# A change to a kernel

A Trainium2 kernel in raw Bass. Each change is traced through the code before it is run; then its result is given, and at the end why.

## The inputs

From the reference program:

~~~python
kernel_name = 'mk_prb_d1_jaxref_r8_2b400a'
_drawn_inputs = setup_inputs
def setup_inputs(seed: int=0):
    np.random.seed(seed)
    _w = jnp.asarray
    def _L0_attn_setup():
        import jax, jax.numpy as jnp
        import numpy as np
        B, S, D, H, F = (4, 1024, 128, 16, 64)
        DK = D // H
        EPS = 1e-06
        def _heads(x, W, b):
            y = jnp.einsum('bsd,de->bse', x, W) + b
            return y.reshape(x.shape[0], x.shape[1], H, DK).transpose(0, 2, 1, 3)
        key = jax.random.key(seed)
        ks = jax.random.split(key, 6)
        scale = 1.0 / np.sqrt(D)
        x = jax.random.normal(ks[0], (B, S, D), dtype=jnp.float32)
        Wq = jax.random.normal(ks[1], (D, D), dtype=jnp.float32) * scale
        Wk = jax.random.normal(ks[2], (D, D), dtype=jnp.float32) * scale
        Wv = jax.random.normal(ks[3], (D, D), dtype=jnp.float32) * scale
        Wo = jax.random.normal(ks[4], (D, D), dtype=jnp.float32) * scale
        rw = jax.random.normal(ks[5], (H, DK, F), dtype=jnp.float32) / np.sqrt(DK)
        zb = jnp.zeros((D,), dtype=jnp.float32)
        return {'x': x, 'Wq': Wq, 'bq': zb, 'Wk': Wk, 'bk': zb, 'Wv': Wv, 'bv': zb, 'Wo': Wo, 'bo': zb, 'rw': rw}
    _L0_attn_in = _L0_attn_setup()
    def _L0_ffn_setup():
        import jax, jax.numpy as jnp
        import numpy as np
        E, H, I = (8, 128, 512)
        B, S = (4, 256)
        key = jax.random.key(seed)
        k0, k1, k2, k3 = jax.random.split(key, 4)
        s = 0.02
        return {'hidden_states': jax.random.normal(k0, (B, S, H), dtype=jnp.float32), 'w1': jax.random.normal(k1, (E, H, I), dtype=jnp.float32) * s, 'b1': jnp.zeros((E, I), dtype=jnp.float32), 'w2': jax.random.normal(k2, (E, I, H), dtype=jnp.float32) * s, 'b2': jnp.zeros((E, H), dtype=jnp.float32), 'wr': jax.random.normal(k3, (H, E), dtype=jnp.float32) * s, 'br': jnp.zeros((E,), dtype=jnp.float32)}
    _L0_ffn_in = _L0_ffn_setup()
    _d = {'L0_attn_x': _L0_attn_in['x'], 'L0_attn_Wq': _L0_attn_in['Wq'], 'L0_attn_bq': _L0_attn_in['bq'], 'L0_attn_Wk': _L0_attn_in['Wk'], 'L0_attn_bk': _L0_attn_in['bk'], 'L0_attn_Wv': _L0_attn_in['Wv'], 'L0_attn_bv': _L0_attn_in['bv'], 'L0_attn_Wo': _L0_attn_in['Wo'], 'L0_attn_bo': _L0_attn_in['bo'], 'L0_attn_rw': _L0_attn_in['rw'], 'L0_ffn_w1': _L0_ffn_in['w1'], 'L0_ffn_b1': _L0_ffn_in['b1'], 'L0_ffn_w2': _L0_ffn_in['w2'], 'L0_ffn_b2': _L0_ffn_in['b2'], 'L0_ffn_wr': _L0_ffn_in['wr'], 'L0_ffn_br': _L0_ffn_in['br']}
    _x0 = _d['L0_attn_x']
    _d['L0_attn_x'] = jax.random.normal(jax.random.fold_in(jax.random.key(seed), 1), (16, 256, 128), dtype=_x0.dtype)
    del _x0
    return _d
def setup_inputs(seed=0):
    import zlib
    import numpy as np
    out = dict(_drawn_inputs(seed))
    spreads = {'L0_attn_bq': (0.0, 0.8),
     'L0_attn_bk': (0.0, 0.8),
     'L0_attn_bv': (0.0, 0.1),
     'L0_attn_bo': (0.0, 0.1),
     'L0_ffn_b1': (0.0, 0.636),
     'L0_ffn_b2': (0.0, 0.1),
     'L0_ffn_br': (0.0, 0.1)}
    factors = {}
    for name, (base, spread) in spreads.items():
        noise = np.random.default_rng([zlib.crc32(name.encode()), seed]).standard_normal(out[name].shape)
        drawn = base * np.exp(spread * noise) if base else spread * noise
        out[name] = jnp.asarray(drawn.astype(out[name].dtype))
    for name, factor in factors.items():
        out[name] = (out[name] * factor).astype(out[name].dtype)
    return out
~~~

## The kernel

This version passes the check below.

~~~python
from contextlib import ExitStack
import concourse.bass as bass
from concourse import mybir
F32 = mybir.dt.float32
F32R = mybir.dt.float32r
BF16 = mybir.dt.bfloat16
I32 = mybir.dt.int32
ALU = mybir.AluOpType
ACT = mybir.ActivationFunctionType
AX = mybir.AxisListType
P = 128
D = 128
NBATCH, S = 16, 256
K = S // P
TILES = NBATCH * K
ROWS = NBATCH * S
H, DK, F = 16, 8, 64
G = 4
GH = H // G
GD = GH * DK
NC = H * F // P
HD = D // NC
E, I = 8, 512
IB = I // P
SLOTS = TILES + E - 1
XW = D + 2
CB = 2
CT = CB * K
CN = CB * S
CHUNKS = NBATCH // CB
VW = D + E
RT = 8
SLOT_RING = 10
RES_RING = 6
Y_RING = 8
RING = 3
EARLY = 4
COMP = I * E // P
COMP2 = D * E // P
BP = (2 * D + E) // E
CW = COMP + COMP2 + E
LN_EPS = 1e-5
EPS = 1e-6
def build(nc, x, Wq, bq, Wk, bk, Wv, bv, Wo, bo, rw, w1, b1, w2, b2, wr, br, out):
    ctx = ExitStack()
    with ctx:
        def sb(name, shape, dt):
            return ctx.enter_context(nc.sbuf_tensor(name, shape, dt))
        def sem(name):
            return ctx.enter_context(nc.semaphore(name))
        def strided(ap, dims):
            return bass.AP(ap.tensor, ap.offset, [list(ap.ap[0])] + [list(d) for d in dims])
        sorted_x = nc.dram_tensor("sorted_x", [SLOTS * P, XW], F32, kind="Internal").ap()
        resid = nc.dram_tensor("resid", [ROWS, D], F32, kind="Internal").ap()
        ident = sb("ident", [P, P], F32)
        before = sb("before", [P, P], BF16)
        ones_b = sb("ones_b", [P, P], BF16)
        ones_f = sb("ones_f", [P, XW], F32)
        wq_sb = sb("wq_sb", [P, D], F32)
        wk_sb = sb("wk_sb", [P, D], F32)
        wvr_sb = sb("wvr_sb", [P, VW], F32)
        wo_sb = sb("wo_sb", [P, D], F32)
        bq_col = sb("bq_col", [P, 1], F32)
        bk_col = sb("bk_col", [P, 1], F32)
        rw_bd = sb("rw_bd", [P, GH * F], F32)
        head_mask = sb("head_mask", [P, P], F32)
        row_i = sb("row_i", [P, 1], I32)
        bit_i = sb("bit_i", [P, 2], I32)
        bit_f = sb("bit_f", [P, 2], F32)
        den_eps = sb("den_eps", [P, 1], F32)
        ln_eps = sb("ln_eps", [P, 1], F32)
        comp = sb("comp", [P, CW], F32)
        comp_part = [sb(f"comp_part{n}", [P, CW], BF16) for n in range(3)]
        bias_vro = sb("bias_vro", [P, VW + D], BF16)
        bias_vr, bias_o = bias_vro[:, 0:VW], bias_vro[:, VW:VW + D]
        b1_rows = sb("b1_rows", [P, E * I], BF16)
        b2_rows = sb("b2_rows", [P, E * D], BF16)
        w1_hi = sb("w1_hi", [P, E * I], F32R)
        w1_lo = sb("w1_lo", [P, E * I], F32R)
        stage = [sb(f"stage{n}", [P, 2 * I], F32) for n in range(2)]
        x_all = sb("x_all", [P, NBATCH, K * D], F32)
        rows_all = sb("rows_all", [P, TILES, XW], F32)
        w2_sb = rows_all[:, :, :].rearrange("p t w -> p (t w)")[:, 0:E * IB * D]
        xnT = [sb(f"xnT{n}", [P, CN], F32) for n in range(2)]
        q_all = sb("q_all", [P, NBATCH * S], F32)
        k_all = sb("k_all", [P, NBATCH * S], F32)
        v_all = sb("v_all", [P, NBATCH, K * D], F32)
        v_ones = [sb(f"v_ones{n}", [P, K, NC, 2 * HD], F32) for n in range(2)]
        stats = sb("stats", [P, TILES, 6], F32)
        meanvar = sb("meanvar", [P, TILES, 2], F32)
        std = sb("std", [P, TILES], F32)
        rstd = sb("rstd", [P, TILES], F32)
        k_feat = [sb(f"k_feat{n}", [P, G * K * 2, P + 1], F32) for n in range(2)]
        q_feat = [sb(f"q_feat{n}", [P, NC, S], F32) for n in range(2)]
        kv_T = [sb(f"kv_T{n}", [P, 2, P], F32) for n in range(2)]
        kv_sum = [sb(f"kv_sum{n}", [P, 2], F32) for n in range(2)]
        o_bias = [sb(f"o_bias{n}", [P, 2], F32) for n in range(2)]
        ka = [sb(f"ka{n}", [P, 2 * S], F32) for n in range(2)]
        pk = [sb(f"pk{n}", [P, 2, S], F32) for n in range(2)]
        inv_den = sb("inv_den", [P, K * H], F32)
        attn_tok = [sb(f"attn_tok{n}", [P, K, D], F32) for n in range(2)]
        res = [sb(f"res{n}", [P, K * D], F32) for n in range(2)]
        logits = sb("logits", [P, TILES, E], F32)
        top8 = sb("top8", [P, TILES, E], F32)
        is_top = sb("is_top", [P, RT, E], F32)
        rank_i = sb("rank_i", [P, RT, E], I32)
        rank_w = sb("rank_w", [P, RT, E], F32)
        top_w = sb("top_w", [P, RT], F32)
        onehot = sb("onehot", [P, E, TILES], BF16)
        keep = sb("keep", [P, E, TILES], BF16)
        upto = sb("upto", [P, E, TILES], BF16)
        earlier = sb("earlier", [P, E, TILES], BF16)
        cnt_i = sb("cnt_i", [P, E], I32)
        tiles_i = sb("tiles_i", [P, E], I32)
        tiles_f = sb("tiles_f", [P, E], F32)
        tiles_upto = sb("tiles_upto", [P, E], F32)
        first_slot = sb("first_slot", [P, E], F32)
        place_a = sb("place_a", [P, E, TILES], F32)
        place_b = sb("place_b", [P, E, TILES], F32)
        place_f = sb("place_f", [P, TILES], F32)
        place_i = sb("place_i", [P, TILES], I32)
        slot_no_i = sb("slot_no_i", [P, SLOTS], I32)
        slot_no = sb("slot_no", [P, SLOTS], F32)
        passed = sb("passed", [P, SLOTS, E], F32)
        expert_f = sb("expert_f", [P, SLOTS], F32)
        expert_no = sb("expert_no", [P, SLOTS], I32)
        gate_d = sb("gate_d", [P, TILES], F32)
        gate_e = sb("gate_e", [P, TILES], F32)
        gate_s = sb("gate_s", [P, TILES], F32)
        slot_rows = [xnT[u // 3][:, (u % 3) * XW:(u % 3 + 1) * XW] if u < 6 else sb(f"slot_rows{u}", [P, XW], F32)
                     for u in range(SLOT_RING)]
        res_slot = [k_all[:, u * D:(u + 1) * D] for u in range(RES_RING)]
        xsT_hi = [sb(f"xsT_hi{u}", [P, P], F32R) for u in range(RING)]
        xsT_lo = [sb(f"xsT_lo{u}", [P, P], F32R) for u in range(RING)]
        hidden = [q_all[:, u * I:(u + 1) * I] for u in range(RING)]
        hidden_T = [q_all[:, (RING + u) * I:(RING + u + 1) * I] for u in range(RING)]
        y_sb = [k_all[:, (RES_RING + u) * D:(RES_RING + u + 1) * D] for u in range(Y_RING)]
        feat = [ctx.enter_context(nc.psum_tensor(f"feat{n}", [P, 1024], F32)) for n in range(2)]
        kv_ps_t = ctx.enter_context(nc.psum_tensor("kv_bank", [P, 512], F32))
        kt_ps_t = ctx.enter_context(nc.psum_tensor("kt_bank", [P, 512], F32))
        o_ps_t = ctx.enter_context(nc.psum_tensor("o_bank", [P, 512], F32))
        w_ps_t = ctx.enter_context(nc.psum_tensor("w_bank", [P, 512], F32))
        xnT_bank = [kv_ps_t[:, :], kt_ps_t[:, :]]
        q_bank = [feat[n][:, 0:CN] for n in range(2)]
        k_bank = [feat[n][:, CN:2 * CN] for n in range(2)]
        v_bank = [t[:, 0:K * VW].rearrange("p (k n) -> p k n", k=K) for t in (o_ps_t, w_ps_t)]
        rank_bank = w_ps_t[:, 0:E * TILES].rearrange("p (e t) -> p e t", e=E)
        count_bank = w_ps_t[:, E * TILES:E * TILES + E]
        kv_bank = kv_ps_t[:, 0:2 * (P + 1)].rearrange("p (a n) -> p a n", a=2)
        o_bank, kt_bank, wo_bank = o_ps_t[:, :], kt_ps_t[:, :], w_ps_t[:, 0:K * D]
        hid_bank = [feat[0][:, 0:I], feat[0][:, I:2 * I]]
        hidT_bank = [feat[1][:, 0:I], feat[1][:, I:2 * I]]
        xsT_bank = kv_ps_t[:, 0:P]
        y_bank = [o_ps_t[:, 0:D], kt_ps_t[:, 0:D]]
        zeroed = sem("zeroed")
        ones_made = sem("ones_made")
        eps_ready = sem("eps_ready")
        consts_ready = sem("consts_ready")
        rank_ready = sem("rank_ready")
        mask_ready = sem("mask_ready")
        bits_ready = sem("bits_ready")
        pool_step = sem("pool_step")
        x_in = [sem(f"x_in{c}") for c in range(CHUNKS)]
        wts_in, comp_in, rw_in = sem("wts_in"), sem("comp_in"), sem("rw_in")
        parts_ready, vro_in, b12_in = sem("parts_ready"), sem("vro_in"), sem("b12_in")
        stage_in = [sem(f"stage_in{n}") for n in range(4)]
        w1_ready, w2_in, filled = sem("w1_ready"), sem("w2_in"), sem("filled")
        stats_ready, mv_ready, std_ready, rstd_ready = sem("stats_ready"), sem("mv_ready"), sem("std_ready"), sem("rstd_ready")
        xn_ready, xn_first = sem("xn_ready"), sem("xn_first")
        xnT_ps, xnT_ready = sem("xnT_ps"), sem("xnT_ready")
        qk_ps, qk_saved = sem("qk_ps"), sem("qk_saved")
        v_ps, v_saved, logits_saved = sem("v_ps"), sem("v_saved"), sem("logits_saved")
        v_spread = sem("v_spread")
        route, spread = sem("route"), sem("spread")
        counted, gate_in, gate_exp, placed, scattered = sem("counted"), sem("gate_in"), sem("gate_exp"), sem("placed"), sem("scattered")
        kf_ps, qf_ps, kv_ps, turn_ps = sem("kf_ps"), sem("qf_ps"), sem("kv_ps"), sem("turn_ps")
        o_ps, pkT_ps, wo_ps = sem("o_ps"), sem("pkT_ps"), sem("wo_ps")
        k_act, k_dve, q_act, q_dve = sem("k_act"), sem("k_dve"), sem("q_act"), sem("q_dve")
        kv_ready, bias_ready, ka_ready, pk_ready = sem("kv_ready"), sem("bias_ready"), sem("ka_ready"), sem("pk_ready")
        inv_ready, tok_ready = sem("inv_ready"), sem("tok_ready")
        r_ready, r_stored = sem("r_ready"), [sem(f"r_stored{n}") for n in range(2)]
        slot_in = [sem(f"slot_in{u}") for u in range(SLOT_RING)]
        res_in = [sem(f"res_in{u}") for u in range(RES_RING)]
        xsT_ps, xs_hi, xs_lo = sem("xsT_ps"), sem("xs_hi"), sem("xs_lo")
        hid_ps, hid_ready = sem("hid_ps"), sem("hid_ready")
        hidT_ps, hidT_ready = sem("hidT_ps"), sem("hidT_ready")
        y_ps, y_gated, y_ready = sem("y_ps"), sem("y_gated"), sem("y_ready")
        y_out = [sem(f"y_out{u}") for u in range(Y_RING)]
        x_b = x.rearrange("b (p k) d -> b p (k d)", k=K)
        res_b = resid.rearrange("(b p k) d -> b p (k d)", p=P, k=K)
        out_rows = out.rearrange("b s d -> (b s) d")
        def due(eng, s, n):
            if n > 0:
                eng.wait_ge(s, n)
        block = ctx.enter_context(nc.Block())
        @block.sync
        def _(sp):
            for c in range(CHUNKS):
                sp.dma_start(x_all[:, CB * c:CB * (c + 1), :],
                             x_b[CB * c:CB * (c + 1)].rearrange("b p n -> p b n")).then_inc(x_in[c], 16)
            sp.wait_ge(parts_ready, 3)
            sp.wait_ge(zeroed, 3)
            for n in range(3):
                sp.dma_start(bias_vro[n:n + 1, :].rearrange("a (p e) -> a p e", e=E),
                             comp_part[n][0:BP, COMP + COMP2:CW]).then_inc(vro_in, 16)
            for h in range(H):
                sp.dma_start(rw_bd[h * DK:(h + 1) * DK, (h % GH) * F:(h % GH + 1) * F], rw[h]).then_inc(rw_in, 16)
            sp.wait_ge(zeroed, 5)
            for n in range(3):
                sp.dma_start(b1_rows[n:n + 1, :].rearrange("a (p e) -> a p e", e=COMP),
                             comp_part[n][:, 0:COMP]).then_inc(b12_in, 16)
                sp.dma_start(b2_rows[n:n + 1, :].rearrange("a (p e) -> a p e", e=COMP2),
                             comp_part[n][:, COMP:COMP + COMP2]).then_inc(b12_in, 16)
            sp.wait_ge(ones_made, 1)
            sp.dma_start(sorted_x.rearrange("(j p) w -> p j w", p=P),
                         strided(ones_f[:, :], [(0, SLOTS), (1, XW)])).then_inc(filled, 16)
            for n in range(2):
                sp.dma_start(stage[n][:, :].rearrange("p (e n) -> p e n", e=2),
                             w1[2 * n:2 * n + 2].rearrange("e p n -> p e n")).then_inc(stage_in[n], 16)
            def store_res(b):
                sp.wait_ge(r_ready, b + 1)
                sp.dma_start(res_b[b], res[b % 2][:, :]).then_inc(r_stored[b % 2], 16)
            def load_slot(j):
                u = j % SLOT_RING
                due(sp, y_out[(j - SLOT_RING) % Y_RING], 16 * ((j - SLOT_RING) // Y_RING + 1))
                sp.dma_start(slot_rows[u][:, :], sorted_x[j * P:(j + 1) * P, :]).then_inc(slot_in[u], 16)
            for b in range(NBATCH - 8):
                store_res(b)
            sp.wait_ge(scattered, 16 * TILES)
            for j in range(2):
                load_slot(j)
            sp.dma_start(w2_sb.rearrange("p (e a d) -> p e a d", e=E, a=IB),
                         w2.rearrange("e (a p) d -> p e a d", p=P)).then_inc(w2_in, 16)
            for j in range(2, SLOT_RING):
                load_slot(j)
            for b in range(NBATCH - 8, NBATCH):
                store_res(b)
            for j in range(SLOT_RING, SLOTS):
                load_slot(j)
        @block.gpsimd
        def _(pool):
            steps = [0]
            def then(ins):
                steps[0] += 1
                ins.then_inc(pool_step, 1)
                pool.wait_ge(pool_step, steps[0])
            pool.memset(ln_eps[:, :], LN_EPS).then_inc(eps_ready, 1)
            then(pool.memset(ident[:, :], 0.0))
            pool.affine_select(out=ident[:, :], in_=ident[:, :], compare_op=ALU.not_equal, fill=1.0, base=0,
                               pattern=[[-1, P]], channel_multiplier=1).then_inc(consts_ready, 1)
            pool.memset(ones_b[:, :], 1.0).then_inc(consts_ready, 1)
            pool.wait_ge(comp_in, 16 * 5)
            then(pool.tensor_copy(comp_part[0][:, :], comp[:, :]))
            then(pool.tensor_tensor(comp[:, :], comp[:, :], comp_part[0][:, :], ALU.subtract))
            then(pool.tensor_copy(comp_part[1][:, :], comp[:, :]))
            then(pool.tensor_tensor(comp[:, :], comp[:, :], comp_part[1][:, :], ALU.subtract))
            pool.tensor_copy(comp_part[2][:, :], comp[:, :]).then_inc(parts_ready, 3)
            def normalise(c, tiles):
                pool.wait_ge(rstd_ready, c + 1)
                for t in tiles:
                    ins = pool.tensor_scalar(rows_all[:, t, 0:D], x_all[:, t // K, (t % K) * D:(t % K + 1) * D],
                                             meanvar[:, t, 0:1], rstd[:, t:t + 1], ALU.subtract, ALU.mult)
                ins.then_inc(xn_ready, 1)
            normalise(0, range(0, 2))
            then(pool.iota(rank_i[:, :, :], [[0, RT], [-1, E]], base=E, channel_multiplier=0))
            pool.tensor_copy(rank_w[:, :, :], rank_i[:, :, :]).then_inc(rank_ready, 1)
            normalise(1, range(CT, 2 * CT))
            pool.memset(ones_f[:, :], 1.0).then_inc(ones_made, 1)
            for c in range(2, CHUNKS):
                normalise(c, range(c * CT, (c + 1) * CT))
            pool.iota(row_i[:, :], [[0, 1]], base=0, channel_multiplier=1).then_inc(mask_ready, 1)
            then(pool.memset(before[:, :], 1.0))
            pool.affine_select(out=before[:, :], in_=before[:, :], compare_op=ALU.is_gt, fill=0.0, base=0,
                               pattern=[[1, P]], channel_multiplier=-1).then_inc(mask_ready, 1)
            then(pool.memset(keep[:, :, :], 1.0))
            pool.memset(keep[:, :, 0:1], 0.0).then_inc(mask_ready, 1)
            for n in range(2):
                pool.memset(k_feat[n][:, :, P:P + 1], EPS).then_inc(mask_ready, 1)
            for n in range(2):
                pool.memset(v_ones[n][:, :, :, HD:2 * HD], 1.0).then_inc(mask_ready, 1)
            then(pool.iota(slot_no_i[:, :], [[1, SLOTS]], base=0, channel_multiplier=0))
            pool.tensor_copy(slot_no[:, :], slot_no_i[:, :]).then_inc(mask_ready, 1)
            pool.iota(rows_all[:, :, D + 1:XW].bitcast(I32), [[K * P, NBATCH], [1, K]], base=0, channel_multiplier=K) \
                .then_inc(mask_ready, 1)
            def split_w1(n):
                c = slice(n * 2 * I, (n + 1) * 2 * I)
                pool.wait_ge(stage_in[n], 16)
                then(pool.tensor_copy(w1_hi[:, c], stage[n % 2][:, :]))
                pool.tensor_tensor(w1_lo[:, c], stage[n % 2][:, :], w1_hi[:, c], ALU.subtract).then_inc(w1_ready, 1)
                if n < 2:
                    pool.wait_ge(w1_ready, n + 1)
                    pool.dma_start(stage[n][:, :].rearrange("p (e n) -> p e n", e=2),
                                   w1[2 * n + 4:2 * n + 6].rearrange("e p n -> p e n")).then_inc(stage_in[n + 2], 16)
            def out_bias(b):
                pool.wait_ge(kv_ready, 2 * (b + 1))
                due(pool, pk_ready, 2 * (b - 1))
                pool.tensor_scalar(o_bias[b % 2][:, :], kv_sum[b % 2][:, :], EPS, den_eps[:, 0:1], ALU.mult, ALU.add) \
                    .then_inc(bias_ready, 1)
            def spread_v(b):
                pool.wait_ge(v_saved, b + 1)
                due(pool, kv_ps, b - 1)
                pool.tensor_copy(v_ones[b % 2][:, :, :, 0:HD].rearrange("p k c d -> p (k c) d"),
                                 v_all[:, b, :].rearrange("p (m d) -> p m d", d=HD)).then_inc(v_spread, 1)
            def scatter(t):
                pool.indirect_dma_start(sorted_x, bass.IndirectOffsetOnAxis(ap=place_i[:, t:t + 1], axis=0),
                                        rows_all[:, t, :], None).then_inc(scattered, 16)
            pool.wait_ge(bits_ready, 1)
            for b in range(2):
                spread_v(b)
            for b in range(NBATCH):
                out_bias(b)
                if b + 2 < NBATCH:
                    spread_v(b + 2)
                if b == 2:
                    pool.wait_ge(placed, 2)
                    pool.wait_ge(filled, 16)
                    pool.wait_ge(mask_ready, 9)
                if 2 <= b < 10:
                    for t in range(4 * (b - 2), 4 * (b - 1)):
                        scatter(t)
                if 10 <= b < 14:
                    split_w1(b - 10)
            def fetch_res(j):
                pool.wait_ge(slot_in[j % SLOT_RING], 16 * (j // SLOT_RING + 1))
                due(pool, y_ready, j - RES_RING + 1)
                pool.indirect_dma_start(res_slot[j % RES_RING], None, resid,
                                        bass.IndirectOffsetOnAxis(ap=slot_rows[j % SLOT_RING][:, D + 1:XW].bitcast(I32), axis=0),
                                        bounds_check=ROWS - 1, oob_is_err=False).then_inc(res_in[j % RES_RING], 16)
            def put(j):
                pool.wait_ge(y_ready, j + 1)
                pool.indirect_dma_start(out_rows, bass.IndirectOffsetOnAxis(ap=slot_rows[j % SLOT_RING][:, D + 1:XW].bitcast(I32), axis=0),
                                        y_sb[j % Y_RING], None, bounds_check=ROWS - 1, oob_is_err=False) \
                    .then_inc(y_out[j % Y_RING], 16)
            for n in range(2):
                pool.wait_ge(r_stored[n], 16 * NBATCH // 2)
            AHEAD = 4
            for j in range(AHEAD):
                fetch_res(j)
            for j in range(SLOTS):
                if j + AHEAD < SLOTS:
                    fetch_res(j + AHEAD)
                put(j)
            for u in range(Y_RING):
                pool.wait_ge(y_out[u], 16 * ((SLOTS - 1 - u) // Y_RING + 1))
        @block.tensor
        def _(pe):
            def turn_rows(c):
                if c == 0:
                    pe.wait_ge(xn_first, 1)
                pe.wait_ge(xn_ready, c + 1)
                due(pe, xnT_ready, c - 1)
                for n in range(CT):
                    ins = pe.transpose(xnT_bank[c % 2][:, n * P:(n + 1) * P], rows_all[:, c * CT + n, 0:D], ident[:, :])
                ins.then_inc(xnT_ps, 1)
            def project(c):
                s = c % 2
                pe.wait_ge(xnT_ready, c + 1)
                due(pe, qk_saved, 2 * c - 2)
                pe.matmul(q_bank[s], wq_sb[:, :], xnT[s][:, :], start=True, stop=True).then_inc(qk_ps, 1)
                pe.matmul(k_bank[s], wk_sb[:, :], xnT[s][:, :], start=True, stop=True).then_inc(qk_ps, 1)
                for h in range(CB):
                    due(pe, logits_saved, 2 * c - 1 + h)
                    for k in range(K):
                        n = K * h + k
                        pe.matmul(v_bank[h][:, k, :], ones_b[:, :], bias_vr, start=True, stop=False)
                        ins = pe.matmul(v_bank[h][:, k, :], xnT[s][:, n * P:(n + 1) * P], wvr_sb[:, :],
                                        start=False, stop=True)
                    ins.then_inc(v_ps, 1)
            pe.wait_ge(consts_ready, 2)
            turn_rows(0)
            pe.wait_ge(wts_in, 16 * 7)
            for c in range(CHUNKS):
                if c + 1 < CHUNKS:
                    turn_rows(c + 1)
                if c == 0:
                    pe.wait_ge(vro_in, 16 * 3)
                project(c)
            def k_features(b):
                s = b % 2
                due(pe, q_act, b)
                due(pe, q_dve, b)
                for k in range(K):
                    for g in range(G):
                        r = slice(GD * g, GD * (g + 1))
                        at = (g % 2) * 512 + k * GH * F
                        ins = pe.matmul(feat[g // 2][:, at:at + GH * F], k_all[r, b * S + k * P:b * S + (k + 1) * P],
                                        rw_bd[r, :], start=True, stop=True)
                ins.then_inc(kf_ps, 1)
            def q_features(b):
                pe.wait_ge(k_act, b + 1)
                pe.wait_ge(k_dve, b + 1)
                for half in range(2):
                    for g in range(G):
                        r = slice(GD * g, GD * (g + 1))
                        at = (g % 2) * 512 + half * S
                        ins = pe.matmul(feat[g // 2][:, at:at + S], rw_bd[r, half * P:(half + 1) * P],
                                        q_all[r, b * S:(b + 1) * S], start=True, stop=True)
                ins.then_inc(qf_ps, 1)
            def key_values(b):
                s = b % 2
                due(pe, kv_ready, 2 * b)
                pe.wait_ge(v_spread, b + 1)
                for par in range(2):
                    for k in range(K):
                        for j in range(G):
                            ins = pe.matmul(kv_bank[GD * j:GD * (j + 1), par, :], v_ones[s][:, k, 2 * j + par, :],
                                            k_feat[s][:, j * 2 * K + k * 2 + par, :], start=(k == 0), stop=(k == K - 1))
                ins.then_inc(kv_ps, 1)
            def turn(i):
                due(pe, ka_ready, i - 1)
                if i <= NBATCH:
                    pe.wait_ge(kv_ready, 2 * i)
                    for par in range(2):
                        ins = pe.transpose(kt_bank[:, par * P:(par + 1) * P], kv_T[(i - 1) % 2][:, par, :], ident[:, :])
                if i >= 3:
                    pe.wait_ge(tok_ready, i - 2)
                    for k in range(K):
                        ins = pe.transpose(kt_bank[:, S + k * P:S + (k + 1) * P], attn_tok[(i - 3) % 2][:, k, :], ident[:, :])
                ins.then_inc(turn_ps, 1)
            def outputs(b):
                s = b % 2
                pe.wait_ge(ka_ready, b + 1)
                pe.wait_ge(q_act, b + 1)
                pe.wait_ge(q_dve, b + 1)
                due(pe, tok_ready, b)
                for par in range(2):
                    for j in range(G):
                        ins = pe.matmul(o_bank[GD * j:GD * (j + 1), par * S:(par + 1) * S],
                                        ka[(b + 1) % 2][:, par * P + GD * j:par * P + GD * (j + 1)],
                                        q_feat[s][:, 2 * j + par, :], start=True, stop=True)
                ins.then_inc(o_ps, 1)
            def turn_outputs(b):
                pe.wait_ge(pk_ready, 2 * (b + 1))
                for k in range(K):
                    for par in range(2):
                        ins = pe.transpose(strided(o_bank[:, k * S + par * GD:k * S + par * GD + 1], [(2 * GD, G), (1, GD)]),
                                           pk[b % 2][:, par, k * P:(k + 1) * P], ident[:, :])
                ins.then_inc(pkT_ps, 1)
            def out_project(b):
                pe.wait_ge(ka_ready, b + 3)
                due(pe, r_ready, b)
                for k in range(K):
                    pe.matmul(wo_bank[:, k * D:(k + 1) * D], ones_b[:, :], bias_o, start=True, stop=False)
                    ins = pe.matmul(wo_bank[:, k * D:(k + 1) * D], ka[(b + 3) % 2][:, S + k * P:S + (k + 1) * P], wo_sb[:, :],
                                    start=False, stop=True)
                ins.then_inc(wo_ps, 1)
            pe.wait_ge(rw_in, 16 * H)
            pe.wait_ge(qk_saved, 2 * CHUNKS)
            for i in range(NBATCH):
                k_features(i)
                if i == 0:
                    pe.wait_ge(spread, 2)
                    pe.wait_ge(mask_ready, 9)
                    pe.wait_ge(logits_saved, 2 * CHUNKS)
                    pe.matmul(rank_bank, before[:, :], onehot[:, :, :], start=True, stop=False)
                    pe.matmul(rank_bank, ones_b[:, :], earlier[:, :, :], start=False, stop=True)
                    pe.matmul(count_bank, ones_b[:, :], strided(upto[:, 0, TILES - 1:TILES], [(TILES, E)]),
                              start=True, stop=True).then_inc(counted, 1)
                if i >= 2:
                    outputs(i - 2)
                if i == 4:
                    pe.wait_ge(placed, 2)
                if i >= 4:
                    out_project(i - 4)
                q_features(i)
                if i >= 2:
                    turn_outputs(i - 2)
                if i >= 1:
                    turn(i)
                key_values(i)
            expert_reg = [pe.alloc_register(f"expert{n}") for n in range(RING)]
            def read_expert(j):
                pe.reg_load(expert_reg[j % RING], expert_no[0:1, j:j + 1])
            def expert_in(j):
                return pe.snap(expert_reg[j % RING], min_val=0, max_val=E - 1)
            def turn_slot(j):
                pe.wait_ge(slot_in[j % SLOT_RING], 16 * (j // SLOT_RING + 1))
                due(pe, xs_hi, j)
                due(pe, xs_lo, j)
                pe.transpose(xsT_bank, slot_rows[j % SLOT_RING][:, 0:D], ident[:, :]).then_inc(xsT_ps, 1)
            def up(j):
                u, bank = j % RING, hid_bank[j % 2]
                e = expert_in(j)
                pe.wait_ge(xs_hi, j + 1)
                pe.wait_ge(xs_lo, j + 1)
                due(pe, hid_ready, j - 1)
                w = bass.ds(e * I, I)
                pe.matmul(bank, ones_b[:, :], b1_rows[:, w], start=True, stop=False)
                pe.matmul(bank, xsT_hi[u][:, :], w1_hi[:, w], start=False, stop=False)
                pe.matmul(bank, xsT_hi[u][:, :], w1_lo[:, w], start=False, stop=False)
                pe.matmul(bank, xsT_lo[u][:, :], w1_hi[:, w], start=False, stop=True).then_inc(hid_ps, 1)
            def turn_hidden(j):
                u = j % RING
                pe.wait_ge(hid_ready, j + 1)
                due(pe, hidT_ready, j - 1)
                for a in range(IB):
                    ins = pe.transpose(hidT_bank[j % 2][:, a * P:(a + 1) * P], hidden[u][:, a * P:(a + 1) * P], ident[:, :])
                ins.then_inc(hidT_ps, 1)
            def down(j):
                u, bank = j % RING, y_bank[j % 2]
                e = expert_in(j)
                pe.wait_ge(hidT_ready, j + 1)
                if j - 2 < EARLY:
                    due(pe, y_gated, j - 1)
                else:
                    pe.wait_ge(y_ready, j - 1)
                pe.matmul(bank, ones_b[:, :], b2_rows[:, bass.ds(e * D, D)], start=True, stop=False)
                for a in range(IB):
                    ins = pe.matmul(bank, hidden_T[u][:, a * P:(a + 1) * P], w2_sb[:, bass.ds(e * IB * D + a * D, D)],
                                    start=False, stop=(a == IB - 1))
                ins.then_inc(y_ps, 1)
            pe.wait_ge(placed, 3)
            pe.wait_ge(w1_ready, 4)
            pe.wait_ge(b12_in, 16 * 6)
            outputs(14)
            pe.wait_ge(kv_ready, 2 * NBATCH)
            read_expert(0)
            turn_slot(0)
            out_project(12)
            pe.wait_ge(q_act, NBATCH)
            pe.wait_ge(q_dve, NBATCH)
            up(0)
            turn_outputs(14)
            turn(16)
            outputs(15)
            read_expert(1)
            turn_slot(1)
            out_project(13)
            up(1)
            turn_hidden(0)
            turn_outputs(15)
            turn(17)
            out_project(14)
            read_expert(2)
            turn_slot(2)
            up(2)
            turn_hidden(1)
            turn(18)
            pe.wait_ge(w2_in, 16)
            down(0)
            out_project(15)
            read_expert(3)
            turn_slot(3)
            pe.wait_ge(ka_ready, 18)
            for j in range(3, SLOTS):
                up(j)
                if j + 1 < SLOTS:
                    turn_slot(j + 1)
                turn_hidden(j - 1)
                down(j - 2)
                if j + 1 < SLOTS:
                    read_expert(j + 1)
            turn_hidden(SLOTS - 1)
            down(SLOTS - 2)
            down(SLOTS - 1)
        @block.scalar
        def _(act):
            for dst, src in ((comp[:, 0:COMP], b1.rearrange("e (a n) -> (e a) n", n=COMP)),
                             (comp[:, COMP:COMP + COMP2], b2.rearrange("e (a n) -> (e a) n", n=COMP2)),
                             ):
                act.dma_start(dst, src).then_inc(comp_in, 16)
            act.wait_ge(zeroed, 2)
            vr = comp[:, COMP + COMP2:CW]
            act.dma_start(vr[0:D // E, :], bv.rearrange("(a n) -> a n", n=E)).then_inc(comp_in, 16)
            act.dma_start(vr[D // E:D // E + 1, :], br.rearrange("(a n) -> a n", n=E)).then_inc(comp_in, 16)
            act.dma_start(vr[D // E + 1:BP, :], bo.rearrange("(a n) -> a n", n=E)).then_inc(comp_in, 16)
            for dst, src in ((wq_sb[:, :], Wq), (wk_sb[:, :], Wk), (wvr_sb[:, 0:D], Wv), (wvr_sb[:, D:VW], wr),
                             (bq_col[:, :], bq.rearrange("(p a) -> p a", a=1)),
                             (bk_col[:, :], bk.rearrange("(p a) -> p a", a=1)), (wo_sb[:, :], Wo)):
                act.dma_start(dst, src).then_inc(wts_in, 16)
            def deviation(c):
                act.wait_ge(mv_ready, c + 1)
                t = slice(c * CT, (c + 1) * CT)
                act.activation(std[:, t], meanvar[:, t, 1], ACT.Sqrt, bias=ln_eps[:, 0:1]).then_inc(std_ready, 1)
            def save_xnT(c):
                act.wait_ge(xnT_ps, c + 1)
                due(act, v_ps, 2 * c - 2)
                act.activation(xnT[c % 2][:, :], xnT_bank[c % 2], ACT.Copy).then_inc(xnT_ready, 1)
            def save_qk(c, n):
                bank, bias, dst = ((q_bank, bq_col, q_all), (k_bank, bk_col, k_all))[n]
                act.wait_ge(qk_ps, 2 * c + n + 1)
                act.activation(dst[:, c * CN:(c + 1) * CN], bank[c % 2], ACT.Identity, bias=bias[:, 0:1]).then_inc(qk_saved, 1)
            def save_v(c, h):
                act.wait_ge(v_ps, 2 * c + h + 1)
                act.activation(v_all[:, CB * c + h, :].rearrange("p (k d) -> p k d", k=K), v_bank[h][:, :, 0:D], ACT.Copy) \
                    .then_inc(v_saved, 1)
            act.wait_ge(eps_ready, 1)
            deviation(0)
            deviation(1)
            act.wait_ge(wts_in, 16 * 7)
            save_xnT(0)
            for c in range(CHUNKS):
                if c + 2 < CHUNKS:
                    deviation(c + 2)
                if c + 1 < CHUNKS:
                    save_xnT(c + 1)
                save_qk(c, 0)
                save_qk(c, 1)
                for h in range(CB):
                    save_v(c, h)
            def k_relu(b):
                s = b % 2
                act.wait_ge(kf_ps, b + 1)
                due(act, kv_ps, b - 1)
                act.activation(k_feat[s][:, 0:2 * GH, 0:P], feat[0][:, :].rearrange("p (c n) -> p c n", n=P), ACT.Relu) \
                    .then_inc(k_act, 1)
            def q_relu(b):
                s = b % 2
                act.wait_ge(qf_ps, b + 1)
                due(act, o_ps, b - 1)
                act.activation(q_feat[s][:, 0:NC // 2, :].rearrange("p c n -> p (c n)"), feat[0][:, :], ACT.Relu) \
                    .then_inc(q_act, 1)
            def save_outputs(b):
                s = b % 2
                act.wait_ge(o_ps, b + 1)
                act.wait_ge(bias_ready, b + 1)
                due(act, pkT_ps, b - 1)
                for par in range(2):
                    act.activation(pk[s][:, par, :], o_bank[:, par * S:(par + 1) * S], ACT.Identity,
                                   bias=o_bias[s][:, par:par + 1]).then_inc(pk_ready, 1)
            def save_turned(i):
                lo = 0 if i <= NBATCH else S
                hi = 2 * S if i >= 3 else S
                act.wait_ge(turn_ps, i)
                due(act, o_ps, i - 2)
                due(act, wo_ps, i - 4)
                act.activation(ka[i % 2][:, lo:hi], kt_bank[:, lo:hi], ACT.Copy).then_inc(ka_ready, 1)
            act.wait_ge(mask_ready, 9)
            for i in range(NBATCH):
                k_relu(i)
                if i == 0:
                    act.wait_ge(gate_in, 1)
                    act.activation(gate_e[:, :], gate_d[:, :], ACT.Exp).then_inc(gate_exp, 1)
                if i >= 2:
                    save_outputs(i - 2)
                q_relu(i)
                if i >= 1:
                    save_turned(i)
            def slot_hi(j):
                act.wait_ge(xsT_ps, j + 1)
                due(act, hid_ps, j - RING + 1)
                act.activation(xsT_hi[j % RING][:, :], xsT_bank, ACT.Copy).then_inc(xs_hi, 1)
            def gelu(j):
                act.wait_ge(hid_ps, j + 1)
                due(act, hidT_ps, j - RING + 1)
                act.activation(hidden[j % RING], hid_bank[j % 2], ACT.Gelu).then_inc(hid_ready, 1)
            save_outputs(14)
            slot_hi(0)
            gelu(0)
            save_turned(16)
            save_outputs(15)
            slot_hi(1)
            gelu(1)
            save_turned(17)
            slot_hi(2)
            gelu(2)
            save_turned(18)
            slot_hi(3)
            for j in range(3, SLOTS):
                gelu(j)
                if j + 1 < SLOTS:
                    slot_hi(j + 1)
        @block.vector
        def _(dve):
            dve.memset(rw_bd[:, :], 0.0).then_inc(zeroed, 1)
            dve.memset(comp[:, COMP + COMP2:CW], 0.0).then_inc(zeroed, 1)
            dve.memset(bias_vro[:, :].bitcast(F32), 0.0).then_inc(zeroed, 1)
            def row_stats(c):
                dve.wait_ge(x_in[c], 16)
                for t in range(c * CT, (c + 1) * CT):
                    ins = dve.bn_stats(stats[:, t, :], x_all[:, t // K, (t % K) * D:(t % K + 1) * D])
                ins.then_inc(stats_ready, 1)
                dve.wait_ge(stats_ready, c + 1)
                for t in range(c * CT, (c + 1) * CT):
                    ins = dve.bn_aggr(meanvar[:, t, :], stats[:, t, :])
                ins.then_inc(mv_ready, 1)
            def row_scale(c):
                dve.wait_ge(std_ready, c + 1)
                t = slice(c * CT, (c + 1) * CT)
                dve.reciprocal(rstd[:, t], std[:, t]).then_inc(rstd_ready, 1)
            def save_logits(c):
                for h in range(CB):
                    dve.wait_ge(v_saved, 2 * c + h + 1)
                    t = CT * c + K * h
                    dve.tensor_copy(logits[:, t:t + K, :], v_bank[h][:, :, D:VW]).then_inc(logits_saved, 1)
            steps = [0]
            def then(ins):
                steps[0] += 1
                ins.then_inc(route, 1)
                dve.wait_ge(route, steps[0])
            def pick(n):
                ts = slice(n * RT, (n + 1) * RT)
                dve.wait_ge(logits_saved, (n + 1) * RT // K)
                for t in range(n * RT, (n + 1) * RT):
                    ins = dve.max(top8[:, t, :], logits[:, t, :])
                then(ins)
                then(dve.tensor_tensor(is_top[:, :, :], logits[:, ts, :], strided(top8[:, n * RT, 0:1], [(E, RT), (0, E)]),
                                       ALU.is_equal))
                if n == 0:
                    dve.wait_ge(rank_ready, 1)
                then(dve.tensor_tensor(is_top[:, :, :], is_top[:, :, :], rank_w[:, :, :], ALU.mult))
                then(dve.tensor_reduce(top_w[:, :], is_top[:, :, :], AX.X, ALU.max))
                then(dve.tensor_tensor(onehot[:, :, ts].rearrange("p e t -> p t e"), is_top[:, :, :],
                                       strided(top_w[:, 0:1], [(1, RT), (0, E)]), ALU.is_equal))
            row_stats(0)
            row_scale(0)
            dve.wait_ge(rstd_ready, 1)
            for t in range(2, CT):
                ins = dve.tensor_scalar(rows_all[:, t, 0:D], x_all[:, t // K, (t % K) * D:(t % K + 1) * D],
                                        meanvar[:, t, 0:1], rstd[:, t:t + 1], ALU.subtract, ALU.mult)
            ins.then_inc(xn_first, 1)
            row_stats(1)
            row_scale(1)
            dve.memset(b1_rows[:, :].bitcast(F32), 0.0).then_inc(zeroed, 1)
            dve.memset(b2_rows[:, :].bitcast(F32), 0.0).then_inc(zeroed, 1)
            for c in range(CHUNKS):
                if c + 2 < CHUNKS:
                    row_stats(c + 2)
                    row_scale(c + 2)
                save_logits(c)
                if c % 2 == 1:
                    pick(c // 2)
            flat = lambda m: m[:, :, :].rearrange("p e t -> p (e t)")
            dve.wait_ge(mask_ready, 3)
            then(dve.tensor_tensor_scan(flat(upto), flat(keep), flat(onehot), 0.0, ALU.mult, ALU.add))
            dve.tensor_tensor(earlier[:, :, :], upto[:, :, :], onehot[:, :, :], ALU.subtract).then_inc(spread, 2)
            dve.tensor_tensor(gate_d[:, :], top8[:, :, 1], top8[:, :, 0], ALU.subtract).then_inc(gate_in, 1)
            dve.wait_ge(mask_ready, 1)
            then(dve.tensor_scalar(bit_i[:, 0:1], row_i[:, :], 3, 1, ALU.arith_shift_right, ALU.bitwise_and))
            then(dve.tensor_scalar(bit_i[:, 1:2], row_i[:, :], 4, 1, ALU.arith_shift_right, ALU.bitwise_and))
            then(dve.tensor_copy(bit_f[:, :], bit_i[:, :]))
            then(dve.tensor_copy(head_mask[:, F:P], strided(bit_f[:, 0:1], [(0, F)])))
            then(dve.tensor_scalar(head_mask[:, 0:F], head_mask[:, F:P], -1.0, 1.0, ALU.mult, ALU.add))
            dve.tensor_scalar(den_eps[:, :], bit_f[:, 1:2], EPS, None, ALU.mult).then_inc(bits_ready, 1)
            def count_slots():
                dve.wait_ge(counted, 1)
                then(dve.tensor_scalar(cnt_i[:, :], count_bank, float(P - 1), None, ALU.add))
                then(dve.tensor_scalar(tiles_i[:, :], cnt_i[:, :], 7, None, ALU.arith_shift_right))
                then(dve.tensor_copy(tiles_f[:, :], tiles_i[:, :]))
                then(dve.tensor_tensor_scan(tiles_upto[:, :], ones_f[:, 0:E], tiles_f[:, :], 0.0, ALU.mult, ALU.add))
                then(dve.tensor_tensor(first_slot[:, :], tiles_upto[:, :], tiles_f[:, :], ALU.subtract))
                then(dve.tensor_scalar(first_slot[:, :], first_slot[:, :], float(P), None, ALU.mult))
            def place_rows():
                then(dve.tensor_tensor(place_a[:, :, :], rank_bank, strided(first_slot[:, 0:1], [(1, E), (0, TILES)]),
                                       ALU.add))
                then(dve.tensor_tensor(place_b[:, :, :], place_a[:, :, :], onehot[:, :, :], ALU.mult))
                then(dve.tensor_reduce(place_f[:, :], place_b[:, :, :].rearrange("p e t -> p t e"), AX.X, ALU.add))
                dve.tensor_copy(place_i[:, :], place_f[:, :]).then_inc(placed, 1)
                dve.wait_ge(gate_exp, 1)
                then(dve.tensor_scalar(gate_s[:, :], gate_e[:, :], 1.0, None, ALU.add))
                dve.reciprocal(rows_all[:, :, D], gate_s[:, :]).then_inc(placed, 1)
            def name_experts():
                then(dve.tensor_tensor(passed[:, :, :], strided(slot_no[:, 0:1], [(1, SLOTS), (0, E)]),
                                       strided(tiles_upto[:, 0:1], [(0, SLOTS), (1, E)]), ALU.is_ge))
                then(dve.tensor_reduce(expert_f[:, :], passed[:, :, :], AX.X, ALU.add))
                dve.tensor_scalar(expert_no[:, :], expert_f[:, :], float(E - 1), None, ALU.min).then_inc(placed, 1)
            def k_relu(b):
                s = b % 2
                dve.wait_ge(kf_ps, b + 1)
                due(dve, kv_ps, b - 1)
                dve.tensor_scalar(k_feat[s][:, 2 * GH:4 * GH, 0:P], feat[1][:, :].rearrange("p (c n) -> p c n", n=P),
                                  0.0, None, ALU.max).then_inc(k_dve, 1)
            def q_relu(b):
                s = b % 2
                dve.wait_ge(qf_ps, b + 1)
                due(dve, o_ps, b - 1)
                dve.tensor_scalar(q_feat[s][:, NC // 2:NC, :].rearrange("p c n -> p (c n)"), feat[1][:, :],
                                  0.0, None, ALU.max).then_inc(q_dve, 1)
            def residual(b):
                dve.wait_ge(wo_ps, b + 1)
                due(dve, r_stored[b % 2], 16 * (b // 2))
                dve.tensor_tensor(res[b % 2][:, :], wo_bank, x_all[:, b, :], ALU.add).then_inc(r_ready, 1)
            def token_rows(b):
                s = b % 2
                dve.wait_ge(pkT_ps, b + 1)
                dve.reciprocal(inv_den[:, :].rearrange("p (c h) -> p c h", h=2),
                               strided(o_bank[:, HD:HD + 1], [(2 * HD, K * NC), (DK, 2)])).then_inc(inv_ready, 1)
                dve.wait_ge(inv_ready, b + 1)
                due(dve, turn_ps, b + 1)
                dve.tensor_tensor(strided(attn_tok[s][:, 0, 0:1], [(HD, K * NC), (DK, 2), (1, DK)]),
                                  strided(o_bank[:, 0:1], [(2 * HD, K * NC), (DK, 2), (1, DK)]),
                                  strided(inv_den[:, 0:1], [(2, K * NC), (1, 2), (0, DK)]), ALU.mult).then_inc(tok_ready, 1)
            def mask_kv(b):
                s = b % 2
                dve.wait_ge(kv_ps, b + 1)
                due(dve, turn_ps, b - 1)
                due(dve, bias_ready, b - 1)
                for par in range(2):
                    dve.scalar_tensor_tensor(out=kv_T[s][:, par, :], in0=kv_bank[:, par, 0:P],
                                             scalar=kv_bank[:, par, P:P + 1], in1=head_mask[:, :],
                                             op0=ALU.add, op1=ALU.mult,
                                             accum_out=kv_sum[s][:, par:par + 1]).then_inc(kv_ready, 1)
            dve.wait_ge(mask_ready, 9)
            for i in range(NBATCH):
                k_relu(i)
                if i >= 4:
                    residual(i - 4)
                q_relu(i)
                if i >= 2:
                    token_rows(i - 2)
                mask_kv(i)
                if i == 0:
                    count_slots()
                if i == 1:
                    place_rows()
                if i == 2:
                    name_experts()
            def slot_lo(j):
                u = j % RING
                dve.wait_ge(xs_hi, j + 1)
                due(dve, hid_ps, j - RING + 1)
                dve.tensor_tensor(xsT_lo[u][:, :], xsT_bank, xsT_hi[u][:, :].bitcast(F32), ALU.subtract).then_inc(xs_lo, 1)
            def save_hidT(j):
                dve.wait_ge(hidT_ps, j + 1)
                due(dve, y_ps, j - RING + 1)
                dve.tensor_copy(hidden_T[j % RING], hidT_bank[j % 2]).then_inc(hidT_ready, 1)
            def gate_y(j):
                dve.wait_ge(y_ps, j + 1)
                dve.tensor_scalar(y_sb[j % Y_RING], y_bank[j % 2], slot_rows[j % SLOT_RING][:, D:D + 1], None,
                                  ALU.mult).then_inc(y_gated, 1)
            def add_res(j):
                dve.wait_ge(y_gated, j + 1)
                dve.wait_ge(res_in[j % RES_RING], 16 * (j // RES_RING + 1))
                dve.tensor_tensor(y_sb[j % Y_RING], y_sb[j % Y_RING], res_slot[j % RES_RING], ALU.add) \
                    .then_inc(y_ready, 1)
            def finish_y(j):
                dve.wait_ge(y_ps, j + 1)
                dve.wait_ge(res_in[j % RES_RING], 16 * (j // RES_RING + 1))
                due(dve, y_out[j % Y_RING], 16 * (j // Y_RING))
                dve.scalar_tensor_tensor(out=y_sb[j % Y_RING], in0=y_bank[j % 2],
                                         scalar=slot_rows[j % SLOT_RING][:, D:D + 1], in1=res_slot[j % RES_RING],
                                         op0=ALU.mult, op1=ALU.add).then_inc(y_ready, 1)
            residual(12)
            slot_lo(0)
            token_rows(14)
            residual(13)
            slot_lo(1)
            save_hidT(0)
            token_rows(15)
            residual(14)
            slot_lo(2)
            save_hidT(1)
            gate_y(0)
            residual(15)
            slot_lo(3)
            for j in range(3, SLOTS):
                save_hidT(j - 1)
                if j - 2 < EARLY:
                    gate_y(j - 2)
                else:
                    finish_y(j - 2)
                if j + 1 < SLOTS:
                    slot_lo(j + 1)
                if j == EARLY + 1:
                    for n in range(EARLY):
                        add_res(n)
            save_hidT(SLOTS - 1)
            finish_y(SLOTS - 2)
            finish_y(SLOTS - 1)
_NAMES = ["x", "Wq", "bq", "Wk", "bk", "Wv", "bv", "Wo", "bo", "rw", "w1", "b1", "w2", "b2", "wr", "br"]
def kernel(L0_attn_x, L0_attn_Wq, L0_attn_bq, L0_attn_Wk, L0_attn_bk, L0_attn_Wv, L0_attn_bv, L0_attn_Wo, L0_attn_bo,
           L0_attn_rw, L0_ffn_w1, L0_ffn_b1, L0_ffn_w2, L0_ffn_b2, L0_ffn_wr, L0_ffn_br):
    import numpy as np
    import concourse.bacc as bacc
    from concourse.bass_utils import run_bass_kernel_spmd
    given = [L0_attn_x, L0_attn_Wq, L0_attn_bq, L0_attn_Wk, L0_attn_bk, L0_attn_Wv, L0_attn_bv, L0_attn_Wo, L0_attn_bo,
             L0_attn_rw, L0_ffn_w1, L0_ffn_b1, L0_ffn_w2, L0_ffn_b2, L0_ffn_wr, L0_ffn_br]
    nc = bacc.Bacc("TRN2", target_bir_lowering=False, num_devices=1)
    arrays, args = {}, []
    for name, a in zip(_NAMES, given):
        a = np.ascontiguousarray(a)
        arrays[f"in_{name}"] = a
        args.append(nc.dram_tensor(f"in_{name}", a.shape, mybir.dt.from_np(a.dtype), kind="ExternalInput").ap())
    out = nc.dram_tensor("out", [NBATCH, S, D], F32, kind="ExternalOutput").ap()
    build(nc, *args, out)
    r = run_bass_kernel_spmd(nc, [arrays], core_ids=[0])
    return r.results[0]["out"]
~~~

## The check

Each version is built for the chip and then run in the instruction-level simulator with its race detector on. The run must end, and the outputs must be finite and agree with the reference within bounds. A version can fail by a data race, a semaphore race, a deadlock, NaN or inf, wrong values, a read of memory that it has not written, or a refusal by the build. The simulator fills memory that was never written with NaN and refuses most reads of bytes that still belong to an earlier tile. The race detector takes semaphore waits and drains, with what follows from them, as order. Queue order serves between TensorE's matmuls and transposes, except in the row-tile case below; on another engine it does not order a compute instruction's write after an earlier compute instruction's read, whatever the distance. It also counts as data races, when nothing orders them, two engines on one PSUM bank and 32-partition quadrant, reads included; two matmuls from different row tiles of one tiling mode into one bank and quadrant; and two Pool instructions in which different Q7 cores both read or both write the same 16 partitions, the cores being counted from each operand's start partition. A wait on an engine's compute instruction covers its earlier compute instructions. Most reads of SBUF or PSUM bytes last written under another tensor's name are refused, padding included.

## Change 1, to the kernel above

~~~diff
--- before.py
+++ after.py
@@ -224,7 +224,7 @@
                 u = j % SLOT_RING
                 due(sp, y_out[(j - SLOT_RING) % Y_RING], 16 * ((j - SLOT_RING) // Y_RING + 1))
                 sp.dma_start(slot_rows[u][:, :], sorted_x[j * P:(j + 1) * P, :]).then_inc(slot_in[u], 16)
-            for b in range(NBATCH - 8):
+            for b in range(NBATCH - 5):
                 store_res(b)
             sp.wait_ge(scattered, 16 * TILES)
             for j in range(2):
@@ -233,7 +233,7 @@
                          w2.rearrange("e (a p) d -> p e a d", p=P)).then_inc(w2_in, 16)
             for j in range(2, SLOT_RING):
                 load_slot(j)
-            for b in range(NBATCH - 8, NBATCH):
+            for b in range(NBATCH - 5, NBATCH):
                 store_res(b)
             for j in range(SLOT_RING, SLOTS):
                 load_slot(j)
@@ -307,6 +307,7 @@
             pool.wait_ge(bits_ready, 1)
             for b in range(2):
                 spread_v(b)
+            moved = [0]
             for b in range(NBATCH):
                 out_bias(b)
                 if b + 2 < NBATCH:
@@ -315,11 +316,16 @@
                     pool.wait_ge(placed, 2)
                     pool.wait_ge(filled, 16)
                     pool.wait_ge(mask_ready, 9)
-                if 2 <= b < 10:
-                    for t in range(4 * (b - 2), 4 * (b - 1)):
-                        scatter(t)
-                if 10 <= b < 14:
-                    split_w1(b - 10)
+                if b < 2:
+                    split_w1(b)
+                if b >= 2:
+                    for n in range(3 if b < 6 else 2):
+                        if b + 1 < NBATCH and n < 2:
+                            pool.wait_ge((kf_ps, qf_ps)[n], b + 2)
+                        scatter(moved[0])
+                        moved[0] += 1
+            for n in range(2, 4):
+                split_w1(n)
             def fetch_res(j):
                 pool.wait_ge(slot_in[j % SLOT_RING], 16 * (j // SLOT_RING + 1))
                 due(pool, y_ready, j - RES_RING + 1)
~~~

### Trace

1. The diff, in its order.
 - Hunks 1 and 2 (sync): `store_res` 0..10 now precede `sp.wait_ge(scattered, 16 * TILES)`, and 11..15 follow the slot loads. They touch `res`, `resid`, `r_ready`, `r_stored`.
 - Hunk 3 (gpsimd): adds the Python counter `moved`.
 - Hunk 4: `split_w1(0)` and `split_w1(1)` move to b=0 and b=1. Scatters spread over b=2..15, with new waits on `kf_ps` and `qf_ps`. `split_w1(2)` and `split_w1(3)` run after the loop. They touch `stage`, `w1_hi`, `w1_lo`, `w1_ready`, `stage_in`, `rows_all`, `sorted_x`, `scattered`.

2. Scatter count. For b=2..5 the range is 3, which gives 12. For b=6..15 it is 2, which gives 20. The total is 32 = `TILES`, with `moved` running 0..31 once each. `scattered` therefore ends at 512, exactly what SP waits for. The tuple `(kf_ps, qf_ps)[n]` is indexed only when `n < 2` holds, so the third scatter at b=2..5 has no out-of-range index.

3. Does hunk 1 make the residual ring wait in a circle? `residual(b)` waits `r_stored[b % 2]` for `16 * (b // 2)`.
 - Inside the DVE loop the last is `residual(11)`, needing 80 on `r_stored[1]`: stores 1, 3, 5, 7, 9, all before the scatter wait.
 - `residual(12)` needs 96 on `r_stored[0]`: stores 0, 2, 4, 6, 8, 10, also before it.
 - `residual(13)` needs store 11, which comes after it. `store_res(10)` needs `r_ready` 11, from `residual(10)` at i=14.
 So SP reaches the scatter wait using only loop work, and the question becomes whether the scatters need anything after the DVE loop.

4. New Pool waits, first trip b=2. Scatter 0 waits `kf_ps` 4, which is `k_features(3)`; scatter 1 waits `qf_ps` 4, which is `q_features(3)`. Pool has already done `out_bias(2)` (`bias_ready` 3) and `spread_v(4)` (`v_spread` 5).
 - PE reaches `k_features(3)` after `key_values(2)`, which needs `v_spread` 3, and needs `q_act` 3 and `q_dve` 3.
 - Before `q_features(3)` comes `outputs(1)`, needing `ka_ready` 2 and `tok_ready` 1. `save_turned(2)` follows `turn(2)`, which needs `kv_ready` 4.
 - On ACT the latest `save_outputs` ahead of `k_relu(3)` is `save_outputs(0)`, needing `bias_ready` 1.
 - DVE's `mask_kv(2)` needs `bias_ready` 1.
 Everything required of Pool is already posted.

5. Middle trip b=8: the waits are `kf_ps` 10 and `qf_ps` 10. PE iteration 9 needs `outputs(7)` with `ka_ready` 8, and `out_project(5)` with `ka_ready` 8 and `r_ready` 5. `residual(4)` needs stores 0 and 2, which SP has issued. ACT ahead of `k_relu(9)` needs at most `bias_ready` 7, against 9 posted. No return edge to Pool's later instructions exists.

6. Last trips. At b=14 the waits are 16 on both, met by `k_features(15)` and `q_features(15)` in PE's loop. At b=15 `b + 1 < NBATCH` is false, so no wait beyond the count of 16 is requested. `out_bias(15)` needs `kv_ready` 32, from `mask_kv(15)`, and `pk_ready` 28, from `save_outputs(13)` at ACT i=15. `mask_kv(15)` needs `key_values(15)`, the last PE item of the loop, with `v_spread` 16, posted at b=13. Thus all scatters issue without post-loop PE work, and SP's wait is met.

7. PE's tail waits `w1_ready` 4 before `outputs(14)`. Pool now increments it to 2 at b=0 and b=1, and to 4 after the loop. Between these, does Pool wait for anything in PE's tail? Step 6 shows it does not. `r_stored` 128 is waited on only after the last `split_w1`, so that edge is behind.

8. Early `split_w1(0)`: it waits `stage_in[0]` 16. SP issues that load after `parts_ready`, `zeroed` 5, and `ones_made`. Pool posts `parts_ready` and `ones_made` before its batch loop; DVE posts `zeroed` 5 early. Both loads are issued ahead of the first `store_res`. No cycle.

9. Stage reuse. In `split_w1(0)` the copy is waited through `pool_step`; the subtraction increments `w1_ready`, and `pool.wait_ge(w1_ready, n + 1)` precedes the DMA rewriting `stage[0]` with experts 4 and 5. At n=1 the wait is 2. Only Pool raises this semaphore. After the loop, n=2 and n=3 wait `stage_in[2]` and `stage_in[3]`, each its own semaphore, and read `stage[0]` and `stage[1]`. Reads and refills are ordered. `w1_hi` slices 0..3 are each written once and PE reads them after count 4; their dtypes and engines are unchanged.

10. Scatter data. `placed` 2 covers `place_i` and the gate column, `mask_ready` 9 the row numbers, `filled` 16 the prior fill of `sorted_x`; all waited at b=2 before scatter 0. Normalised rows come from Pool and, for tiles 2 and 3, DVE. DVE posts `placed` far behind those writes. Destination rows are distinct, as the ranking is untouched.

11. `w2_sb` lies over `rows_all`. SP starts that DMA after `scattered` 512. The Trainium skill's DMA page says the full count means each DMA's data has landed, so the 32 sources have been read. With 16 increments per scatter and the total being everything issued, no later scatter can fill in for an earlier one. PE's transposes of `rows_all` precede `placed` through the logits chain.

12. Slot loads still follow SP's wait for `scattered` 512, and the scatters still follow `placed` 2, so the loads' order against `xnT` readers is no weaker. For j=0..9 the `due` value is at most 0. `load_slot(10)` needs `y_out[0]` 16, after stores 11..15. `store_res(15)` needs `residual(15)`, behind `gate_y(0)` and hence `down(0)`, which needs `w2_in` and slots 0..2: all issued before store 11. `fetch_res` needs stores 11..15, and `residual(15)` does not need `res_in`; `add_res` does, later. Does the PE tail stall at `out_project(14)`, with `r_ready` 14? That is `residual(13)`, needing store 11, needing `residual(11)` from the loop. It closes.

13. Weighing. No fault was found. The riskiest piece is the scatter pacing together with three more stores ahead of `sp.wait_ge(scattered, 16 * TILES)`. It is closed by `residual(12)` needing only store 10 and by `if b + 1 < NBATCH`, which keeps the last scatters free of tail work. The stage refill is closed by `pool.wait_ge(w1_ready, n + 1)`. The forecast is a pass.

Verdict before the run: it passes the check (chance of passing: 93 in 100).

### Result

The version passed the check.

## Why change 1 passed

A near version deadlocked:

~~~text
DeadlockException: Deadlock detected!
simulate(): machine quiescent with 38 timeline(s) still parked — deadlock:
  Core 0: PL waits for DVE, DVE waits for SP, SP waits for PL.
  Core 0: PL is stuck at I-481 (EventSemaphore, just before kernel.py:297): kv_ready (Sem161) is 28 and must be >= 30. DVE I-6058 (TensorScalarPtr, kernel.py:795) would add 1, but comes 7 instructions after I-6046, where DVE is stuck; 3 more instructions would a
~~~

From that version to this one:

~~~diff
--- before.py
+++ after.py
@@ -225,5 +225,5 @@
                 due(sp, y_out[(j - SLOT_RING) % Y_RING], 16 * ((j - SLOT_RING) // Y_RING + 1))
                 sp.dma_start(slot_rows[u][:, :], sorted_x[j * P:(j + 1) * P, :]).then_inc(slot_in[u], 16)
-            for b in range(NBATCH - 8):
+            for b in range(NBATCH - 5):
                 store_res(b)
             sp.wait_ge(scattered, 16 * TILES)
@@ -234,5 +234,5 @@
             for j in range(2, SLOT_RING):
                 load_slot(j)
-            for b in range(NBATCH - 8, NBATCH):
+            for b in range(NBATCH - 5, NBATCH):
                 store_res(b)
             for j in range(SLOT_RING, SLOTS):
~~~

The tightest spot is the ring of two `res` buffers beside SP's `sp.wait_ge(scattered, 16 * TILES)`. Scatters now run to b=15: 12 for b=2..5, then two per batch, 32 in all. At b=15 `out_bias(15)` waits `kv_ready` 32, so DVE must finish its loop. `residual(b)` there waits `due(dve, r_stored[b % 2], 16 * (b // 2))`. The last in the loop, `residual(11)`, asks for 80 on `r_stored[1]`: stores 1, 3, 5, 7, 9. `for b in range(NBATCH - 5)` issues stores 0..10 ahead of the scatter wait, so both waits are met.

The near version put only stores 0..7 there. `residual(10)`, at i=14, needs 80 on `r_stored[0]`, which takes store 8, behind the scatter wait. DVE likely stopped there; the message does not name the line. `kv_ready` 28 fits `mask_kv(13)` as the last one done, and the 30 that Pool lacks is the wait of `out_bias(14)`. By then 28 scatters had been issued, short of SP's 32. That is the printed ring: PL on DVE, DVE on SP, SP on PL.

In the kernel before the change the same eight stores sufficed, because `if 2 <= b < 10` ended the scatters at b=9. The rule comes from the code's waits and the message.

On a chip. No chip run of this version is shown, and a pass in the simulator leaves that open.

The trace in hindsight. The forecast was right. Step 3 decided it: it found `residual(11)` needing stores 1, 3, 5, 7 and 9, "all before the scatter wait", and step 6 tied the last scatters to `mask_kv(15)`.

Step 13 names the wrong closing line: "closed by `residual(12)` needing only store 10". `residual(12)` follows the DVE loop, and no scatter depends on it. The loop closes with `residual(11)`, whose highest store is 9; `residual(12)` itself needs six stores, 0, 2, 4, 6, 8 and 10.

The counts of the other steps hold when recomputed. The pass settles the open worries over the `kf_ps` and `qf_ps` pacing, the early `split_w1` calls and the `stage` refill in the simulator only. No step rested on left-out lines.

To carry over. When work that one queue waits for in full is spread over later loop trips, list what the last of that work depends on, and check that everything those trips need from the waiting queue is issued before its wait.
